# A change to a kernel

A Trainium2 kernel in raw Bass. Each change is traced through the code before it is run; then its result is given, and at the end why.

## The inputs

From the reference program:

~~~python
kernel_name = 'mk_conv_seq_d1_conv_nhwc64_d2a6d4'
_drawn_inputs = setup_inputs
def setup_inputs(seed: int = 0):
    np.random.seed(seed)
    _w = jnp.asarray
    def _rec_inputs():
        import jax
        import jax.numpy as jnp
        _gk = jax.random.key(seed)
        x = -7.109e-05 + 0.9999 * jax.random.normal(jax.random.fold_in(_gk, 1), (64, 128, 128, 64), jnp.float32)
        return x
    x = _rec_inputs()
    def _L0_conv_setup():
        import jax, jax.numpy as jnp
        import numpy as np
        B, H, W, C = (64, 128, 128, 64)
        BN_EPS = 0.001
        key = jax.random.key(seed)
        ks = jax.random.split(key, 12)
        u = lambda k, shape: jax.random.uniform(k, shape, jnp.float32, -0.05, 0.05)
        return {'x': jax.random.normal(ks[0], (B, H, W, C), jnp.float32), 'gamma': jnp.ones((C,), jnp.float32), 'beta': jnp.zeros((C,), jnp.float32), 'moving_mean': jax.random.normal(ks[1], (C,), jnp.float32) * 0.1, 'moving_var': jnp.ones((C,), jnp.float32) + jax.random.uniform(ks[2], (C,), jnp.float32) * 0.1, 'Wq': u(ks[3], (C, C)), 'bq': jnp.zeros((C,), jnp.float32), 'Wk': u(ks[4], (C, C)), 'bk': jnp.zeros((C,), jnp.float32), 'Wv': u(ks[5], (C, C)), 'bv': jnp.zeros((C,), jnp.float32), 'Wo': u(ks[6], (C, C)), 'bo': jnp.zeros((C,), jnp.float32)}
    _L0_conv_all = _L0_conv_setup()
    _L0_conv_in = {k: v for k, v in _L0_conv_all.items() if k in ('gamma', 'beta', 'moving_mean', 'moving_var', 'Wq', 'bq', 'Wk', 'bk', 'Wv', 'bv', 'Wo', 'bo', )}
    del _L0_conv_all
    return {
        "x": x,
        "L0_conv_gamma": _L0_conv_in["gamma"],
        "L0_conv_beta": _L0_conv_in["beta"],
        "L0_conv_moving_mean": _L0_conv_in["moving_mean"],
        "L0_conv_moving_var": _L0_conv_in["moving_var"],
        "L0_conv_Wq": _L0_conv_in["Wq"],
        "L0_conv_bq": _L0_conv_in["bq"],
        "L0_conv_Wk": _L0_conv_in["Wk"],
        "L0_conv_bk": _L0_conv_in["bk"],
        "L0_conv_Wv": _L0_conv_in["Wv"],
        "L0_conv_bv": _L0_conv_in["bv"],
        "L0_conv_Wo": _L0_conv_in["Wo"],
        "L0_conv_bo": _L0_conv_in["bo"],
    }
def setup_inputs(seed=0):
    import zlib
    import numpy as np
    out = dict(_drawn_inputs(seed))
    spreads = {'L0_conv_gamma': (1.0, 0.2),
     'L0_conv_beta': (0.0, 0.1),
     'L0_conv_bq': (0.0, 0.8),
     'L0_conv_bk': (0.0, 0.8),
     'L0_conv_bv': (0.0, 0.348),
     'L0_conv_bo': (0.0, 0.1)}
    factors = {'L0_conv_moving_var': 4.037, 'L0_conv_Wq': 8.0, 'L0_conv_Wk': 8.0, 'L0_conv_Wv': 7.619}
    for name, (base, spread) in spreads.items():
        noise = np.random.default_rng([zlib.crc32(name.encode()), seed]).standard_normal(out[name].shape)
        drawn = base * np.exp(spread * noise) if base else spread * noise
        out[name] = jnp.asarray(drawn.astype(out[name].dtype))
    for name, factor in factors.items():
        out[name] = (out[name] * factor).astype(out[name].dtype)
    return out
~~~

## The kernel

This version passes the check below.

~~~python
from contextlib import ExitStack
import concourse.bass as bass
from concourse import mybir
F32 = mybir.dt.float32
ALU = mybir.AluOpType
ACT = mybir.ActivationFunctionType
AX_X = mybir.AxisListType.X
BN_EPS = 0.001
GROUP = 4
RING = 4
DMA_INC = 16
def build(nc: bass.Bass, x, gamma, beta, mean, var, wq, bq, wk, bk, wv, bv, wo, bo, out):
    B, H, W, C = x.shape
    PAIRS = GROUP // 2
    N = B * H // GROUP
    VW = C + 2
    SCALE = float(C) ** -0.5
    assert W == 128 and 2 * C == 128 and N % RING == 0 and N >= 3 * RING
    x_groups = x.rearrange("b h w c -> (b h) w c").rearrange("(g s) w c -> g w s c", s=GROUP)
    out_groups = out.rearrange("b h w c -> (b h) w c").rearrange("(g s) w c -> g w s c", s=GROUP)
    with ExitStack() as ctx:
        def sb(name, shape, dtype=F32):
            return ctx.enter_context(nc.sbuf_tensor(name, shape, dtype))
        def psum(name, shape=(128, 512)):
            return ctx.enter_context(nc.psum_tensor(name, list(shape), F32))
        def sem(name):
            return ctx.enter_context(nc.semaphore(name))
        def sem_ring(name):
            return [sem(f"{name}{i}") for i in range(RING)]
        x_in = sb("x_in", [128, RING, GROUP, C])
        xT = sb("xT", [128, RING, PAIRS, W])
        g = sb("g", [128, RING, PAIRS, W])
        v_aug = sb("v_aug", [128, RING, GROUP, VW])
        probs = sb("probs", [128, 2, GROUP, W])
        probsT = sb("probsT", [128, 2, GROUP, W])
        row_max = sb("row_max", [128, RING, GROUP])
        top = sb("top", [128, RING, GROUP])
        neg_top = sb("neg_top", [128, RING, GROUP])
        inv_sum = sb("inv_sum", [128, RING, GROUP])
        x_scaled_rows = sb("x_scaled_rows", [128, RING, GROUP, C])
        attn = sb("attn", [128, RING, GROUP, C])
        y = sb("y", [128, RING, GROUP, C])
        ident = sb("ident", [128, 128])
        w_g = sb("w_g", [128, 2, C])
        w_v = sb("w_v", [128, 2, C + 1])
        g_bias = sb("g_bias", [128, 1])
        v_bias = sb("v_bias", [128, C + 1])
        a_row = sb("a_row", [128, C])
        w_raw = sb("w_raw", [C, 4, C])
        w_fold = sb("w_fold", [C, 3, C])
        w_foldT = sb("w_foldT", [C, 3, 2, C])
        norm_col = sb("norm_col", [C, 4])
        norm_row = sb("norm_row", [128, 5, C])
        bias_col = sb("bias_col", [C, 3])
        bias_fold = sb("bias_fold", [C, 3])
        bias_wide = sb("bias_wide", [C, 2, 128])
        ab_col = sb("ab_col", [C, 2])
        b_row = sb("b_row", [128, C])
        col_tmp = sb("col_tmp", [C, 3])
        row_tmp = sb("row_tmp", [128, 3, C])
        xg_ps, v_ps, probsT_ps, attn_ps = (psum(n) for n in ("xg_ps", "v_ps", "probsT_ps", "attn_ps"))
        score_ps = [psum(f"score_ps{i}", (128, 2, 512)) for i in range(2)]
        x_loaded = sem_ring("x_loaded")
        y_stored = sem_ring("y_stored")
        xT_made = sem_ring("xT_made")
        g_made = sem_ring("g_made")
        v_made = sem_ring("v_made")
        scores_made = sem_ring("scores_made")
        probsT_made = sem_ring("probsT_made")
        attn_made = sem_ring("attn_made")
        xT_kept = sem_ring("xT_kept")
        g_kept = sem_ring("g_kept")
        v_kept = sem_ring("v_kept")
        max_found = sem_ring("max_found")
        top_found = sem_ring("top_found")
        neg_top_found = sem_ring("neg_top_found")
        probs_found = sem_ring("probs_found")
        probsT_kept = sem_ring("probsT_kept")
        sum_inverted = sem_ring("sum_inverted")
        attn_kept = sem_ring("attn_kept")
        x_scaled = sem_ring("x_scaled")
        y_found = sem_ring("y_found")
        params_loaded = sem("params_loaded")
        pool_const = sem("pool_const")
        dve_setup = sem("dve_setup")
        pe_setup = sem("pe_setup")
        act_setup = sem("act_setup")
        COL_VAR, ROW_VAR, FOLDED, TRANSPOSED, BIASED, WIDE, DVE_READY = 1, 2, 23, 24, 25, 26, 35
        PARAM_DMAS = 4 + 4 + 5 + 3
        POOL_CONSTS = 4
        class Turn:
            def __init__(self, eng, r, dma):
                self.r = r
                self.uses = {k: eng.snap(r + k) if k else r for k in range(-1, 3)}
                self.dma = {k: eng.snap((r + k) * DMA_INC) for k in range(-1, 3)} if dma else {}
        def uses(r, n):
            k = n // RING + 1
            return r + k if isinstance(r, int) else r.uses[k]
        def dma_uses(r, n):
            k = n // RING + 1
            return DMA_INC * (r + k) if isinstance(r, int) else r.dma[k]
        def group(r, n):
            return (r if isinstance(r, int) else r.r) * RING + n
        def parts(n):
            return n % RING
        block = ctx.enter_context(nc.Block())
        def pipeline(eng, step, dma=False):
            for t in range(-3, 2 * RING):
                step(0, t, True)
            with eng.Fori(2, N // RING - 1) as r:
                turn = Turn(eng, r, dma)
                for t in range(RING):
                    step(turn, t, False)
            for t in range(RING + 3):
                step(N // RING - 1, t, True)
        def exists(r, n, peeled):
            return not peeled or 0 <= group(r, n) < N
        @block.sync
        def _(sp):
            for i, w in enumerate((wq, wk, wv, wo)):
                sp.dma_start(w_raw[:, i, :], w).then_inc(params_loaded, DMA_INC)
            for i, v in enumerate((gamma, beta, mean, var)):
                sp.dma_start(norm_col[:, i:i + 1], v.rearrange("(c o) -> c o", o=1)).then_inc(params_loaded, DMA_INC)
            for i, v in enumerate((gamma, beta, mean, var, bo)):
                sp.dma_start(norm_row[:, i, :], v.rearrange("(o c) -> o c", o=1).broadcast_to([128, C])).then_inc(params_loaded, DMA_INC)
            for i, v in enumerate((bq, bk, bv)):
                sp.dma_start(bias_col[:, i:i + 1], v.rearrange("(c o) -> c o", o=1)).then_inc(params_loaded, DMA_INC)
            def load(r, n, peeled):
                if not exists(r, n, peeled):
                    return
                if exists(r, n - RING, peeled):
                    sp.wait_ge(xT_made[parts(n)], uses(r, n - RING))
                    sp.wait_ge(x_scaled[parts(n)], uses(r, n - RING))
                sp.dma_start(x_in[:, parts(n), :, :], x_groups[group(r, n)]).then_inc(x_loaded[parts(n)], DMA_INC)
            def store(r, n, peeled):
                if not exists(r, n, peeled):
                    return
                sp.wait_ge(y_found[parts(n)], uses(r, n))
                sp.dma_start(out_groups[group(r, n)], y[:, parts(n), :, :]).then_inc(y_stored[parts(n)], DMA_INC)
            for n in range(2):
                load(0, n, True)
            def step(r, t, peeled):
                store(r, t - 3, peeled)
                load(r, t + RING + 1, peeled)
            for t in range(-3, 2 * RING):
                step(0, t, True)
            with sp.Fori(2, N // RING - 2) as r:
                turn = Turn(sp, r, False)
                for t in range(RING):
                    step(turn, t, False)
            for t in range(RING):
                step(N // RING - 2, t, True)
            for t in range(RING + 3):
                step(N // RING - 1, t, True)
            for s in y_stored:
                sp.wait_ge(s, DMA_INC * (N // RING))
        @block.gpsimd
        def _(pool):
            nc.gpsimd.memset(ident[:], 0.0).then_inc(pool_const, 1)
            nc.gpsimd.memset(w_g[:], 0.0).then_inc(pool_const, 1)
            nc.gpsimd.memset(w_v[:], 0.0).then_inc(pool_const, 1)
            nc.gpsimd.memset(v_aug[:], 1.0).then_inc(pool_const, 1)
            pool.wait_ge(pool_const, POOL_CONSTS)
            nc.gpsimd.affine_select(out=ident[:], in_=ident[:], compare_op=ALU.not_equal, fill=1.0, base=0,
                                    pattern=[[-1, 128]], channel_multiplier=1).then_inc(pool_const, 1)
            a_b = a_row[:, None, :].broadcast_to([128, GROUP, C])
            pool.wait_ge(dve_setup, DVE_READY)
            def step(r, t, peeled):
                n = t - 3
                if exists(r, n, peeled):
                    s = parts(n)
                    pool.wait_ge(attn_kept[s], uses(r, n))
                    pool.wait_ge(x_scaled[s], uses(r, n))
                    if exists(r, n - RING, peeled):
                        pool.wait_ge(y_stored[s], dma_uses(r, n - RING))
                    nc.gpsimd.tensor_tensor(y[:, s], attn[:, s], x_scaled_rows[:, s], ALU.add).then_inc(y_found[s], 1)
                n = t + 1
                if exists(r, n, peeled):
                    s = parts(n)
                    pool.wait_ge(x_loaded[s], dma_uses(r, n))
                    if exists(r, n - RING, peeled):
                        pool.wait_ge(y_found[s], uses(r, n - RING))
                    nc.gpsimd.tensor_tensor(x_scaled_rows[:, s], x_in[:, s], a_b, ALU.mult).then_inc(x_scaled[s], 1)
            pipeline(pool, step, dma=True)
        @block.scalar
        def _(act):
            act.wait_ge(dve_setup, ROW_VAR)
            nc.scalar.activation(col_tmp[:, 1:2], col_tmp[:, 0:1], ACT.Sqrt).then_inc(act_setup, 1)
            nc.scalar.activation(row_tmp[:, 1, :], row_tmp[:, 0, :], ACT.Sqrt).then_inc(act_setup, 1)
            def step(r, t, peeled):
                n = t - 1
                if exists(r, n, peeled):
                    s = parts(n)
                    act.wait_ge(probsT_made[s], uses(r, n))
                    if exists(r, n - 2, peeled):
                        act.wait_ge(attn_made[parts(n - 2)], uses(r, n - 2))
                    nc.scalar.activation(probsT[:, n % 2], probsT_ps[:].rearrange("p (s w) -> p s w", s=GROUP),
                                         ACT.Copy).then_inc(probsT_kept[s], 1)
                n = t + 2
                if exists(r, n, peeled):
                    s = parts(n)
                    act.wait_ge(g_made[s], uses(r, n))
                    if exists(r, n - RING, peeled):
                        act.wait_ge(scores_made[s], uses(r, n - RING))
                    nc.scalar.activation(g[:, s].rearrange("p k w -> p (k w)"), xg_ps[:, PAIRS * W:2 * PAIRS * W],
                                         ACT.Identity, bias=g_bias[:, 0:1]).then_inc(g_kept[s], 1)
                n = t
                if exists(r, n, peeled):
                    s = parts(n)
                    act.wait_ge(neg_top_found[s], uses(r, n))
                    if exists(r, n - 2, peeled):
                        act.wait_ge(probsT_made[parts(n - 2)], uses(r, n - 2))
                    for q in range(GROUP):
                        last = nc.scalar.activation(probs[:, n % 2, q, :], score_ps[n % 2][:, q % 2, q // 2 * W:(q // 2 + 1) * W],
                                                    ACT.Exp, bias=neg_top[:, s, q:q + 1])
                    last.then_inc(probs_found[s], 1)
            act.wait_ge(dve_setup, DVE_READY)
            pipeline(act, step)
        @block.vector
        def _(dve):
            done = [0]
            def chain(ins):
                done[0] += 1
                ins.then_inc(dve_setup, 1)
                dve.wait_ge(dve_setup, done[0])
            dve.wait_ge(params_loaded, DMA_INC * PARAM_DMAS)
            chain(nc.vector.tensor_scalar(col_tmp[:, 0:1], norm_col[:, 3:4], BN_EPS, None, ALU.add))
            chain(nc.vector.tensor_scalar(row_tmp[:, 0, :], norm_row[:, 3, :], BN_EPS, None, ALU.add))
            assert done[0] == ROW_VAR
            dve.wait_ge(act_setup, 2)
            def refine(root, v, tmp):
                chain(nc.vector.tensor_tensor(tmp, root, root, ALU.mult))
                chain(nc.vector.tensor_tensor(tmp, tmp, v, ALU.mult))
                chain(nc.vector.tensor_scalar(tmp, tmp, -0.5, 1.5, ALU.mult, ALU.add))
                chain(nc.vector.tensor_tensor(root, root, tmp, ALU.mult))
            chain(nc.vector.reciprocal(col_tmp[:, 2:3], col_tmp[:, 1:2]))
            refine(col_tmp[:, 2:3], col_tmp[:, 0:1], col_tmp[:, 1:2])
            chain(nc.vector.tensor_tensor(ab_col[:, 0:1], col_tmp[:, 2:3], norm_col[:, 0:1], ALU.mult))
            chain(nc.vector.tensor_tensor(ab_col[:, 1:2], ab_col[:, 0:1], norm_col[:, 2:3], ALU.mult))
            chain(nc.vector.tensor_tensor(ab_col[:, 1:2], norm_col[:, 1:2], ab_col[:, 1:2], ALU.subtract))
            chain(nc.vector.reciprocal(row_tmp[:, 2, :], row_tmp[:, 1, :]))
            refine(row_tmp[:, 2, :], row_tmp[:, 0, :], row_tmp[:, 1, :])
            chain(nc.vector.tensor_tensor(a_row[:], row_tmp[:, 2, :], norm_row[:, 0, :], ALU.mult))
            chain(nc.vector.tensor_tensor(b_row[:], a_row[:], norm_row[:, 2, :], ALU.mult))
            chain(nc.vector.tensor_tensor(b_row[:], norm_row[:, 1, :], b_row[:], ALU.subtract))
            chain(nc.vector.tensor_tensor(b_row[:], b_row[:], norm_row[:, 4, :], ALU.add))
            chain(nc.vector.tensor_scalar(w_fold[:, 0, :], w_raw[:, 0, :], ab_col[:, 0:1], SCALE, ALU.mult, ALU.mult))
            chain(nc.vector.tensor_scalar(w_fold[:, 1, :], w_raw[:, 1, :], ab_col[:, 0:1], None, ALU.mult))
            chain(nc.vector.tensor_scalar(w_fold[:, 2, :], w_raw[:, 2, :], ab_col[:, 0:1], None, ALU.mult))
            dve.wait_ge(pe_setup, 1)
            chain(nc.vector.tensor_tensor(bias_fold[:], attn_ps[0:C, 0:3], bias_col[:], ALU.add))
            assert done[0] == FOLDED
            dve.wait_ge(pe_setup, 2)
            chain(nc.vector.tensor_copy(w_foldT[:], xg_ps[0:C, 0:3 * 2 * C].rearrange("p (k h c) -> p k h c", k=3, h=2)))
            assert done[0] == TRANSPOSED
            chain(nc.vector.tensor_scalar(bias_fold[:, 0:1], bias_fold[:, 0:1], SCALE, None, ALU.mult))
            assert done[0] == BIASED
            chain(nc.vector.tensor_copy(bias_wide[:], bias_fold[:, 0:3:2, None].broadcast_to([C, 2, 128])))
            assert done[0] == WIDE
            dve.wait_ge(pe_setup, 3)
            dve.wait_ge(pool_const, POOL_CONSTS + 1)
            for h in range(2):
                p = slice(h * C, (h + 1) * C)
                chain(nc.vector.tensor_copy(w_g[p, h, :], v_ps[p, 0:C]))
                chain(nc.vector.tensor_copy(w_v[p, h, 1:C + 1], v_ps[p, C:2 * C]))
                chain(nc.vector.tensor_copy(w_v[p, h, 0:1], v_ps[p, 2 * C + 1:2 * C + 2]))
            chain(nc.vector.tensor_copy(g_bias[:], v_ps[:, 2 * C:2 * C + 1]))
            chain(nc.vector.tensor_copy(v_bias[:, 0:1], v_ps[:, 2 * C + 2:2 * C + 3]))
            chain(nc.vector.tensor_tensor(v_bias[:, 1:C + 1], v_ps[:, 3 * C:4 * C], b_row[:], ALU.add))
            assert done[0] == DVE_READY, done[0]
            v_bias_b = v_bias[:, None, :].broadcast_to([128, GROUP, C + 1])
            def step(r, t, peeled):
                n = t - 3
                if exists(r, n, peeled):
                    s = parts(n)
                    dve.wait_ge(attn_made[s], uses(r, n))
                    nc.vector.reciprocal(inv_sum[:, s, :], attn_ps[:, 0:GROUP * (C + 1)].rearrange("p (s c) -> p s c", s=GROUP)[:, :, C]) \
                        .then_inc(sum_inverted[s], 1)
                n = t + 2
                if exists(r, n, peeled):
                    s = parts(n)
                    dve.wait_ge(xT_made[s], uses(r, n))
                    if exists(r, n - RING, peeled):
                        dve.wait_ge(scores_made[s], uses(r, n - RING))
                    nc.vector.tensor_copy(xT[:, s], xg_ps[:, 0:PAIRS * W].rearrange("p (k w) -> p k w", k=PAIRS)) \
                        .then_inc(xT_kept[s], 1)
                n = t - 3
                if exists(r, n, peeled):
                    s = parts(n)
                    dve.wait_ge(sum_inverted[s], uses(r, n))
                    if exists(r, n - RING, peeled):
                        dve.wait_ge(y_found[s], uses(r, n - RING))
                    nc.vector.tensor_tensor(attn[:, s], attn_ps[:, 0:GROUP * (C + 1)].rearrange("p (s c) -> p s c", s=GROUP)[:, :, 0:C],
                                            inv_sum[:, s, :, None].broadcast_to([128, GROUP, C]),
                                            ALU.mult).then_inc(attn_kept[s], 1)
                n = t
                if exists(r, n, peeled):
                    s = parts(n)
                    dve.wait_ge(scores_made[s], uses(r, n))
                    nc.vector.tensor_reduce(row_max[:, s, :].rearrange("p (k h) -> p h k", h=2),
                                            score_ps[n % 2][:, :, 0:PAIRS * W].rearrange("p h (k w) -> p h k w", k=PAIRS),
                                            AX_X, ALU.max).then_inc(max_found[s], 1)
                    dve.wait_ge(max_found[s], uses(r, n))
                    dve.wait_ge(v_kept[s], uses(r, n))
                    nc.vector.tensor_tensor(top[:, s, :], v_aug[:, s, :, 0], row_max[:, s, :], ALU.add).then_inc(top_found[s], 1)
                    dve.wait_ge(top_found[s], uses(r, n))
                    nc.vector.tensor_tensor(neg_top[:, s, :], v_aug[:, s, :, 0], top[:, s, :], ALU.subtract).then_inc(neg_top_found[s], 1)
                n = t + 2
                if exists(r, n, peeled):
                    s = parts(n)
                    dve.wait_ge(v_made[s], uses(r, n))
                    if exists(r, n - RING, peeled):
                        dve.wait_ge(attn_made[s], uses(r, n - RING))
                    nc.vector.tensor_tensor(v_aug[:, s, :, 0:C + 1], v_ps[:, 0:GROUP * (C + 1)].rearrange("p (s c) -> p s c", s=GROUP),
                                            v_bias_b, ALU.add).then_inc(v_kept[s], 1)
            pipeline(dve, step)
        @block.tensor
        def _(pe):
            pe.wait_ge(dve_setup, FOLDED - 1)
            for i in range(3):
                last = nc.tensor.matmul(attn_ps[0:C, i:i + 1], w_raw[:, i, :], ab_col[:, 1:2], start=True, stop=True)
            last.then_inc(pe_setup, 1)
            pe.wait_ge(pool_const, POOL_CONSTS + 1)
            for i in range(3):
                for h in range(2):
                    last = nc.tensor.transpose(xg_ps[0:C, (2 * i + h) * C:(2 * i + h + 1) * C], w_fold[:, i, :],
                                               ident[0:C, 0:C])
            last.then_inc(pe_setup, 1)
            pe.wait_ge(dve_setup, WIDE)
            wqT, wkT, wvT = (w_foldT[:, i].rearrange("p h c -> p (h c)") for i in range(3))
            for o, lhsT, rhs in ((0, wqT, w_foldT[:, 1, 0, :]),
                                 (C, wvT, w_raw[:, 3, :]),
                                 (2 * C, wkT, bias_fold[:, 0:1]),
                                 (2 * C + 1, wqT, bias_fold[:, 1:2]),
                                 (2 * C + 2, bias_wide[:, 0, :], bias_fold[:, 1:2]),
                                 (3 * C, bias_wide[:, 1, :], w_raw[:, 3, :])):
                last = nc.tensor.matmul(v_ps[:, o:o + rhs.shape[1]], lhsT, rhs, start=True, stop=True)
            last.then_inc(pe_setup, 1)
            pe.wait_ge(dve_setup, DVE_READY)
            w_g_all = w_g[:].rearrange("p h c -> p (h c)")
            w_v_all = w_v[:].rearrange("p h c -> p (h c)")
            def step(r, t, peeled):
                n = t
                if exists(r, n, peeled):
                    s = parts(n)
                    pe.wait_ge(g_kept[s], uses(r, n))
                    for k in range(PAIRS):
                        for h in range(2):
                            half = slice(h * C, (h + 1) * C)
                            last = nc.tensor.matmul(score_ps[n % 2][:, h, k * W:(k + 1) * W], g[half, s, k, :],
                                                    xT[half, s, k, :], start=True, stop=True)
                    last.then_inc(scores_made[s], 1)
                n = t + 2
                if exists(r, n, peeled):
                    s = parts(n)
                    pe.wait_ge(x_loaded[s], dma_uses(r, n))
                    if exists(r, n - 1, peeled):
                        pe.wait_ge(g_kept[parts(n - 1)], uses(r, n - 1))
                    for k in range(PAIRS):
                        last = nc.tensor.transpose(xg_ps[:, k * W:(k + 1) * W],
                                                   x_in[:, s, 2 * k:2 * k + 2, :].rearrange("p s c -> p (s c)"), ident[:])
                    last.then_inc(xT_made[s], 1)
                n = t - 1
                if exists(r, n, peeled):
                    s = parts(n)
                    pe.wait_ge(probs_found[s], uses(r, n))
                    if exists(r, n - 1, peeled):
                        pe.wait_ge(probsT_kept[parts(n - 1)], uses(r, n - 1))
                    for q in range(GROUP):
                        last = nc.tensor.transpose(probsT_ps[:, q * W:(q + 1) * W], probs[:, n % 2, q, :], ident[:])
                    last.then_inc(probsT_made[s], 1)
                n = t + 2
                if exists(r, n, peeled):
                    s = parts(n)
                    pe.wait_ge(xT_kept[s], uses(r, n))
                    nc.tensor.matmul(xg_ps[:, PAIRS * W:2 * PAIRS * W], w_g_all, xT[:, s].rearrange("p k w -> p (k w)"),
                                     start=True, stop=True).then_inc(g_made[s], 1)
                    if exists(r, n - 1, peeled):
                        pe.wait_ge(v_kept[parts(n - 1)], uses(r, n - 1))
                    for k in range(PAIRS):
                        last = nc.tensor.matmul(v_ps[:, k * 2 * (C + 1):(k + 1) * 2 * (C + 1)], xT[:, s, k, :], w_v_all,
                                                start=True, stop=True)
                    last.then_inc(v_made[s], 1)
                n = t - 2
                if exists(r, n, peeled):
                    s = parts(n)
                    pe.wait_ge(probsT_kept[s], uses(r, n))
                    if exists(r, n - 1, peeled):
                        pe.wait_ge(attn_kept[parts(n - 1)], uses(r, n - 1))
                    for q in range(GROUP):
                        last = nc.tensor.matmul(attn_ps[:, q * (C + 1):(q + 1) * (C + 1)], probsT[:, n % 2, q, :],
                                                v_aug[:, s, q, 1:VW], start=True, stop=True)
                    last.then_inc(attn_made[s], 1)
            pipeline(pe, step, dma=True)
_PARAMS = ["gamma", "beta", "moving_mean", "moving_var", "Wq", "bq", "Wk", "bk", "Wv", "bv", "Wo", "bo"]
def kernel(**inputs):
    import numpy as np
    import concourse.bacc as bacc
    from concourse.bass_utils import run_bass_kernel_spmd
    nc = bacc.Bacc("TRN2", target_bir_lowering=False, num_devices=1)
    arrays, aps = {}, []
    for name in ["x"] + ["L0_conv_" + p for p in _PARAMS]:
        a = np.ascontiguousarray(inputs[name])
        arrays[f"in_{name}"] = a
        aps.append(nc.dram_tensor(f"in_{name}", a.shape, mybir.dt.from_np(a.dtype), kind="ExternalInput").ap())
    aps.append(nc.dram_tensor("out_0", inputs["x"].shape, F32, kind="ExternalOutput").ap())
    build(nc, *aps)
    r = run_bass_kernel_spmd(nc, [arrays], core_ids=[0])
    return r.results[0]["out_0"]
~~~

## The check

Each version is built for the chip and then run in the instruction-level simulator with its race detector on. The run must end, and the outputs must be finite and agree with the reference within bounds. A version can fail by a data race, a semaphore race, a deadlock, NaN or inf, wrong values, a read of memory that it has not written, or a refusal by the build. The simulator fills memory that was never written with NaN and refuses most reads of bytes that still belong to an earlier tile. The race detector takes semaphore waits and drains, with what follows from them, as order. Queue order serves between TensorE's matmuls and transposes, except in the row-tile case below; on another engine it does not order a compute instruction's write after an earlier compute instruction's read, whatever the distance. It also counts as data races, when nothing orders them, two engines on one PSUM bank and 32-partition quadrant, reads included; two matmuls from different row tiles of one tiling mode into one bank and quadrant; and two Pool instructions in which different Q7 cores both read or both write the same 16 partitions, the cores being counted from each operand's start partition. A wait on an engine's compute instruction covers its earlier compute instructions. Most reads of SBUF or PSUM bytes last written under another tensor's name are refused, padding included.

## Change 1, to the kernel above

~~~diff
--- before.py
+++ after.py
@@ -29,6 +29,7 @@
             return [sem(f"{name}{i}") for i in range(RING)]
         x_in = sb("x_in", [128, RING, GROUP, C])
         xT = sb("xT", [128, RING, PAIRS, W])
+        x_diag = sb("x_diag", [128, RING, PAIRS, 2, W])
         g = sb("g", [128, RING, PAIRS, W])
         v_aug = sb("v_aug", [128, RING, GROUP, VW])
         probs = sb("probs", [128, 2, GROUP, W])
@@ -69,6 +70,7 @@
         probsT_made = sem_ring("probsT_made")
         attn_made = sem_ring("attn_made")
         xT_kept = sem_ring("xT_kept")
+        x_diag_made = sem_ring("x_diag_made")
         g_kept = sem_ring("g_kept")
         v_kept = sem_ring("v_kept")
         max_found = sem_ring("max_found")
@@ -87,7 +89,7 @@
         act_setup = sem("act_setup")
         COL_VAR, ROW_VAR, FOLDED, TRANSPOSED, BIASED, WIDE, DVE_READY = 1, 2, 23, 24, 25, 26, 35
         PARAM_DMAS = 4 + 4 + 5 + 3
-        POOL_CONSTS = 4
+        POOL_CONSTS = 5
         class Turn:
             def __init__(self, eng, r, dma):
                 self.r = r
@@ -160,6 +162,7 @@
             nc.gpsimd.memset(w_g[:], 0.0).then_inc(pool_const, 1)
             nc.gpsimd.memset(w_v[:], 0.0).then_inc(pool_const, 1)
             nc.gpsimd.memset(v_aug[:], 1.0).then_inc(pool_const, 1)
+            nc.gpsimd.memset(x_diag[:], 0.0).then_inc(pool_const, 1)
             pool.wait_ge(pool_const, POOL_CONSTS)
             nc.gpsimd.affine_select(out=ident[:], in_=ident[:], compare_op=ALU.not_equal, fill=1.0, base=0,
                                     pattern=[[-1, 128]], channel_multiplier=1).then_inc(pool_const, 1)
@@ -181,6 +184,16 @@
                     if exists(r, n - RING, peeled):
                         pool.wait_ge(y_found[s], uses(r, n - RING))
                     nc.gpsimd.tensor_tensor(x_scaled_rows[:, s], x_in[:, s], a_b, ALU.mult).then_inc(x_scaled[s], 1)
+                n = t + 2
+                if exists(r, n, peeled):
+                    s = parts(n)
+                    pool.wait_ge(xT_kept[s], uses(r, n))
+                    if exists(r, n - RING, peeled):
+                        pool.wait_ge(scores_made[s], uses(r, n - RING))
+                    for h in range(2):
+                        half = slice(h * C, (h + 1) * C)
+                        last = nc.gpsimd.tensor_copy(x_diag[half, s, :, h, :], xT[half, s])
+                    last.then_inc(x_diag_made[s], 1)
             pipeline(pool, step, dma=True)
         @block.scalar
         def _(act):
@@ -211,7 +224,7 @@
                     if exists(r, n - 2, peeled):
                         act.wait_ge(probsT_made[parts(n - 2)], uses(r, n - 2))
                     for q in range(GROUP):
-                        last = nc.scalar.activation(probs[:, n % 2, q, :], score_ps[n % 2][:, q % 2, q // 2 * W:(q // 2 + 1) * W],
+                        last = nc.scalar.activation(probs[:, n % 2, q, :], score_ps[n % 2][:, q // 2, q % 2 * W:(q % 2 + 1) * W],
                                                     ACT.Exp, bias=neg_top[:, s, q:q + 1])
                     last.then_inc(probs_found[s], 1)
             act.wait_ge(dve_setup, DVE_READY)
@@ -297,8 +310,8 @@
                 if exists(r, n, peeled):
                     s = parts(n)
                     dve.wait_ge(scores_made[s], uses(r, n))
-                    nc.vector.tensor_reduce(row_max[:, s, :].rearrange("p (k h) -> p h k", h=2),
-                                            score_ps[n % 2][:, :, 0:PAIRS * W].rearrange("p h (k w) -> p h k w", k=PAIRS),
+                    nc.vector.tensor_reduce(row_max[:, s, :].rearrange("p (k h) -> p k h", h=2),
+                                            score_ps[n % 2][:, :, 0:2 * W].rearrange("p k (h w) -> p k h w", h=2),
                                             AX_X, ALU.max).then_inc(max_found[s], 1)
                     dve.wait_ge(max_found[s], uses(r, n))
                     dve.wait_ge(v_kept[s], uses(r, n))
@@ -344,11 +357,10 @@
                 if exists(r, n, peeled):
                     s = parts(n)
                     pe.wait_ge(g_kept[s], uses(r, n))
+                    pe.wait_ge(x_diag_made[s], uses(r, n))
                     for k in range(PAIRS):
-                        for h in range(2):
-                            half = slice(h * C, (h + 1) * C)
-                            last = nc.tensor.matmul(score_ps[n % 2][:, h, k * W:(k + 1) * W], g[half, s, k, :],
-                                                    xT[half, s, k, :], start=True, stop=True)
+                        last = nc.tensor.matmul(score_ps[n % 2][:, k, 0:2 * W], g[:, s, k, :],
+                                                x_diag[:, s, k].rearrange("p h w -> p (h w)"), start=True, stop=True)
                     last.then_inc(scores_made[s], 1)
                 n = t + 2
                 if exists(r, n, peeled):
~~~

### Trace

1. The hunks, in order.
- New SBUF tensor `x_diag`, [128, 4, 2, 2, 128] fp32.
- New semaphore ring `x_diag_made`, four semaphores.
- `POOL_CONSTS` goes from 4 to 5.
- Pool gains `memset(x_diag[:], 0.0)`, incrementing `pool_const`.
- The Pool step gains a third block at `n = t + 2`: waits on `xT_kept`, `scores_made`; two copies from `xT[half, s]` to `x_diag[half, s, :, h, :]`; `x_diag_made` on the last.
- The Exp reads `score_ps[n % 2][:, q // 2, q % 2 * W:...]`.
- The `tensor_reduce` views become `p k h` and `p k h w`.
- PE waits on `x_diag_made` and issues two K=128 matmuls of 256 columns in place of four K=64 ones.

2. Resources. `x_diag` adds 4·2·2·128·4 = 8 KiB per partition to a total of well under 64 KiB. Semaphores: 21 rings × 4 + 5 = 89. PSUM is still 4 + 2·2 = 8 banks. Each new matmul writes 256 fp32 columns into bank k of the score tensor, within one bank. The Pool copies touch SBUF only.

3. `pool_const`. Five memsets give 5; `pool.wait_ge(pool_const, POOL_CONSTS)` waits for all five; `affine_select` gives 6, and PE and DVE wait for `POOL_CONSTS + 1` = 6. The zero blocks of `x_diag` are written under that name by the memset, which precedes PE's wait and Pool's own wait. No unwritten byte is read.

4. Values. `xT[p, s, k, :]` holds slice 2k+h on partitions h·64..h·64+63. `x_diag[:, s, k, h, :]` holds `xT` on half h and zero on the other half; those zero blocks are never overwritten. `g[:, s, k, :]`ᵀ times `x_diag[:, s, k]` gives, at column h·W + j, the sum over half h only, which equals the old product for (h, k). It now lands in bank k, columns h·W. For q = 2k+h the Exp reads bank `q // 2` = k, columns `q % 2 * W` = h·W. The reduce output `p (k h) -> p k h` puts (k, h) at index 2k+h = q. Shapes: input [128, 2, 2, 128], output [128, 2, 2]. The copy has [64, 2, 128] on both sides. Both readers match the new layout.

5. Do the two copies conflict on Pool? Copy h=0 reads `xT` and writes `x_diag` on partitions 0-63; copy h=1 does so on 64-127. The partition sets are disjoint, so no 16 partitions are read or written by both. Input and output of each copy start at the same partition.

6. Copy h=1 against its neighbours. With cores counted from each operand's start partition, copy h=1 (start 64) has core 0 on partitions 64-79, core 1 on 80-95, up to core 3 on 112-127. The neighbour before the pair is `tensor_tensor(x_scaled_rows[:, s], x_in[:, s], a_b, ALU.mult)`, with start partition 0, so core 4 reads and writes partitions 64-79. The check counts two Pool instructions in which different Q7 cores both read or both write the same 16 partitions. Here core 4 reads partitions 64-79 in the multiply and core 0 reads them in the copy; both also write them. The rule as stated names partitions, not bytes. The Trainium skill, GPSIMD Engine Reference, states that consecutive Pool instructions are no barrier between cores: a core starts the next instruction when its own share ends. So only a wait or an explicit drain can order the two.

7. Is the multiply ordered before copy h=1? Run the peeled steps. t=-3: all three n (-6, -2, -1) are absent. t=-2: only the copy block, n=0, after `xT_kept[0] >= 1`; the memsets and `affine_select` are covered through `dve_setup >= 35`, since DVE waited for `pool_const >= 6`. t=-1: the multiply for n=0 issues after `x_loaded[0] >= 16` and increments `x_scaled[0]`. Then the copies for n=1 wait only `xT_kept[1] >= 1`, as n-4 is absent. That increment follows `xT_made[1]`, which follows `x_loaded[1]` and `g_kept[0]`. The load of group 1 is in `for n in range(2): load(0, n, True)` with no wait on `x_scaled`. Nothing in that chain passes through `x_scaled[0]`. The multiply of group 0 and copy h=1 of group 1 are unordered.

8. The earlier pair. Copy h=1 of group 0 (t=-2) is followed by the multiply of group 0 (t=-1), whose only wait is `x_loaded[0] >= 16`, a DMA issued before any of this. `x_diag_made[0]` is waited on by PE only. Core 0 of the copy and core 4 of the multiply thus both read and both write partitions 64-79 with no order. This is the first conflict. In the passing code every Pool operand starts at partition 0 and spans 128, so one core always serves a given group and the rule never applied; the change introduces the first operand starting at 64.

9. Middle trip, for example group 42's copy (t step 40): waits `xT_kept[2] >= 11` and `scores_made[2] >= 10` (group 38). The multiply just before is for group 41. `xT_kept` of group 42 rests on load 42, which waited on `x_scaled` of group 38, not 41. The unordered pair recurs on every step, through group 2047.

10. Is `xT` overwritten while Pool reads it? DVE writes `xT[:, s]` for n after `scores_made[s] >= uses(r, n - RING)`; those scores waited on `x_diag_made` of n-4. That increment sits on the last copy, and the check lets a wait on a compute instruction cover the engine's earlier compute instructions. Ordered. `x_diag[:, s]` for n is rewritten after `scores_made[s]` of n-4, so PE's read is finished first.

11. Deadlock? PE step t needs `x_diag_made(t)`, produced at the end of Pool step t-2. That step needs `attn_kept(t-5)` (DVE step t-2, after PE step t-3), `x_loaded(t-1)`, `xT_kept(t)` (DVE step t-2, after PE step t-2's transposes and scores of t-4) and `scores_made(t-4)`. All come from PE steps before t. `y_stored(t-9)` comes from SP step t-6; load t-1 is in the same SP step and needs `x_scaled(t-5)`, from Pool step t-6. No cycle forms. Counts: `Turn.uses` covers k = -1..2; n = t+2 up to 5 gives k = 2, n-4 down to -2 gives k = 0. Each ring slot is incremented once per group, 512 times in all.

12. PSUM order for scores. Scores n overwrite `score_ps[n % 2]` after `g_kept(n)` (ACT step n-2, before Exp n-2), but PE step n-1 waited on `probs_found(n-2)`, which follows the Exp and the reduce. All matmuls now use the full 128 rows, so the row-tile rule falls away.

13. Weighing. Build limits, values, semaphore counts, cross-engine order and progress all close. The one fault is the Pool copy starting at partition 64 beside full-width Pool instructions with no wait between them (steps 6 to 9). It is met at t=-2/-1, independent of schedule. The uncertainty is whether the detector also requires the same bytes; if so, repeated copies into a slot are ordered through `scores_made` and the version passes. By the rule as stated, the forecast is a data race.

Verdict before the run: it fails with a data race (chance of passing: 42 in 100).

### Result

The version failed with a data race.

~~~text
RaceCondition: Serialization hazard (Pool instruction with Q7 core 0 reading SBUF partitions 64-79 then Pool instruction with Q7 core 4 reading SBUF partitions 64-79): the earlier instruction is Pool instruction #13 and engine Pool is only synchronized with Pool instructions through #11 when the current instruction issues; two Q7 cores both reading, or both writing, the same 16 SBUF partitions at the same time can corrupt data and hang the Pool engine (seen on trn2 hardware). Make the Pool engine wait for the earlier instruction's completion before it issues the current one.
Earlier instruction:
I-237 :  PL TensorCopy out=[dt.float32@x_diag_set+131200:[[2048, 64], [256, 2], [1, 128]]] in=[dt.float32@xT_set+65536:[[1024, 64], [1, 256]]]  update:S[x_diag_made0]++1
Current instruction:
I-239 :  PL TensorTensor wait:S[x_loaded0]>=16 out=[dt.float32@x_scaled_rows_set:[[1024, 128], [1, 256]]] in=[dt.float32@x_in_set:[[1024, 128], [1, 256]], dt.float32@a_row_set:[[64, 128], [0, 4], [1, 64]]] op=AluOpType.mult  update:S[x_scaled0]++1
~~~

## Trying a fix

Step 8 found this pair: #13, I-237, is group 0's copy `h=1` with core 0 on partitions 64-79, and I-239 is group 0's multiply with core 4 there, waiting only `x_loaded0`. Step 7's reverse pair needs its own wait, so both boundaries between numberings must be closed.

~~~diff
--- before.py
+++ after.py
@@ -170,4 +170,6 @@
             pool.wait_ge(dve_setup, DVE_READY)
             def step(r, t, peeled):
+                if exists(r, t + 1, peeled):
+                    pool.wait_ge(x_diag_made[parts(t + 1)], uses(r, t + 1))
                 n = t - 3
                 if exists(r, n, peeled):
@@ -189,4 +191,6 @@
                     s = parts(n)
                     pool.wait_ge(xT_kept[s], uses(r, n))
+                    if exists(r, n - 1, peeled):
+                        pool.wait_ge(x_scaled[parts(n - 1)], uses(r, n - 1))
                     if exists(r, n - RING, peeled):
                         pool.wait_ge(scores_made[s], uses(r, n - RING))
~~~

Each step first waits for the previous step's copies through `x_diag_made`, then waits for its own multiply, which covers the add, before the new copies. Both waits name Pool increments already issued, so they add no cycle, and their indices stay within `Turn.uses`. The last copies are covered at t=N-2. The remaining risk is a different race that the first message hid; values and semaphore counts are unchanged. Chance of passing: 90 in 100.

The patched version passed the check.

This pass confirms the two waits together; neither was tested alone, and it was not run on a chip. They cure the fault and keep `x_diag` with its K=128 matmuls. Given up is the overlap of Q7 cores across both boundaries in each step. The `x_scaled` wait also holds back copy h=0, whose numbering matches its neighbours'; it could stand just before copy h=1.

## Why change 1 failed

The rule comes from the check and the message: different Q7 cores that both read or both write the same 16 partitions conflict without a wait or an explicit drain between the two Pool instructions, even on different tensors. In the first kernel the multiply was protected because every Pool operand started at partition 0. The message reports corruption and hangs on trn2; this kernel was not run on a chip.

The trace in hindsight. Step 8 decided it, and step 7 holds for the reverse pair. The counts in steps 2, 9 and 11 recompute. Step 12 is false in "All matmuls now use the full 128 rows": the setup matmuls, such as those on `w_raw[:, i, :]`, contract over 64 rows, all starting at partition 0. Step 6 took its core numbering from the check. The result settles the doubt of step 13: shared bytes are not required, since the copy reads `xT` while the multiply reads `x_in` and `a_row`. The patched version bears out step 6, that a wait can order the two.

To carry over. When a change adds a Pool instruction, or moves one, so that an operand starts at a partition other than the start of another Pool instruction's operand, map cores to partitions for it and for the Pool instructions before and after it. Find a wait or an explicit drain that orders each pair in which different cores both read or both write the same 16 partitions, even on different tensors.
